# A change to a kernel

A Trainium2 kernel in raw Bass. Each change is traced through the code before it is run; then its result is given, and at the end why.

## The inputs

From the reference program:

~~~python
kernel_name = 'mk_gnn_ffn_d1_gnn_r64_30b0cf'
~~~

The reference program's inputs, by name, type and shape:

~~~text
x: float32 [20000, 512]
src: int32 [10000]
dst: int32 [10000]
L0_gnn_Wl0: float32 [512, 512]
L0_gnn_bl0: float32 [512]
L0_gnn_Wr0: float32 [512, 512]
L0_gnn_br0: float32 [512]
L0_gnn_att0: float32 [4, 128]
L0_gnn_bias0: float32 [512]
L0_gnn_Wl1: float32 [512, 512]
L0_gnn_bl1: float32 [512]
L0_gnn_Wr1: float32 [512, 512]
L0_gnn_br1: float32 [512]
L0_gnn_att1: float32 [4, 128]
L0_gnn_bias1: float32 [512]
L0_ffn_gfc1_w: float32 [512, 512]
L0_ffn_gfc1_b: float32 [512]
L0_ffn_gfc2_w: float32 [8, 512]
L0_ffn_gfc2_b: float32 [8]
L0_ffn_W1: float32 [32, 512]
L0_ffn_b1: float32 [32]
L0_ffn_W2: float32 [512, 32]
L0_ffn_b2: float32 [512]
L0_ffn_ln_g: float32 [512]
L0_ffn_ln_b: float32 [512]
L0_ffn_tv_W1: float32 [8, 32, 512]
L0_ffn_tv_b1: float32 [8, 32]
L0_ffn_tv_W2: float32 [8, 512, 32]
L0_ffn_tv_b2: float32 [8, 512]
L0_ffn_tv_ln_g: float32 [8, 512]
L0_ffn_tv_ln_b: float32 [8, 512]
~~~

## The kernel

This version passes the check below. Parts that the changes do not touch are left out, as marked.

~~~python
import numpy as np
from contextlib import ExitStack
import concourse.bass as bass
from concourse import mybir
F32 = mybir.dt.float32
F32R = mybir.dt.float32r
BF16 = mybir.dt.bfloat16
I32 = mybir.dt.int32
U32 = mybir.dt.uint32
ALU = mybir.AluOpType
ACT = mybir.ActivationFunctionType
AX = mybir.AxisListType
P = 128
D = 512
H = 4
C = D // H
KC = D // P
F = 32
FS = 3 * F + 2
NE = 8
SLOPE = 0.2
# ... lines 22 to 28 left out
TAIL = 9
WARM = 6
LEAD = 7
R = 18
OWN, SRC = 0, 1
XR = 8
# ... lines 35 to 41 stand in the diff
GX = 9
OR = 6
FY = 8
RT = 5
VR = 12
def pipeline(n, steps):
    for k in range(-max(a for _, a in steps), n):
        for step, ahead in steps:
            if 0 <= k + ahead < n:
                step(k + ahead)
def need(eng, sem, value):
    if value > 0:
        eng.wait_ge(sem, value)
def chunks(ap):
    return ap.rearrange("p (c n) -> p c n", c=KC)
def heads(ap):
    return ap.rearrange("p (h c) -> p h c", h=H)
def bcast(row):
    return row.rearrange("(a d) -> a d", a=1).to_broadcast([P, row.shape[0]])
def as_row(row):
    return row.rearrange("(a d) -> a d", a=1)
# ... lines 63 to 70 left out
def group(nc, c, name, products, **rings):
    s = {p: c.enter_context(nc.semaphore(f"{name}_{p}")) for p in products.split()}
    for p, n in rings.items():
        s[p] = [c.enter_context(nc.semaphore(f"{name}_{p}{u}")) for u in range(n)]
    c.callback(lambda: clear(nc, [q for v in s.values() for q in (v if type(v) is list else [v])]))
    return s
def build(nc, x, xT, xT_rest, src, dst, w, out):
    N, E = x.shape[0], src.shape[0]
    n_tiles = -(-N // P)
    n_full, n_rest = divmod(N, P)
    e_full, e_rest = divmod(E, P)
    e_tiles = e_full + (e_rest > 0)
    T = e_tiles
    W = T + len(group_sizes(T))
# ... lines 85 to 91 stand in the diff
    nT_table = nc.dram_tensor("nT_table", [-(-n_tiles // GT), P, KC, GT * P], F32, kind="Internal")
    with ctx:
        g = dict(N=N, E=E, n_tiles=n_tiles, n_full=n_full, n_rest=n_rest, e_full=e_full, e_rest=e_rest, e_tiles=e_tiles, T=T,
                 w=w, x=x, xT=xT, xT_rest=xT_rest, src=src, dst=dst, rows=rows, touched=touched, ordered=ordered, trails=trails,
                 out=out, nT_table=nT_table)
        g["ident"] = sb("ident", [P, P])
# ... lines 98 to 100 left out
        g["whi"], g["wlo"] = sb("whi", [P, KC, D], F32R), sb("wlo", [P, KC, D], F32R)
        g["node_slot"] = sb("node_slot", [P, n_tiles], I32)
        g["gathered"] = [ctx.enter_context(nc.semaphore(f"gathered{u}")) for u in range(R)]
        g["gathered_before"] = [0] * R
# ... lines 105 to 107 left out
        g["banks"] = [ctx.enter_context(nc.psum_tensor(f"bank{i}", [P, D], F32)) for i in range(8)]
        gnn = ExitStack()
        def sb(name, shape, dt=F32):
            return gnn.enter_context(nc.sbuf_tensor(name, shape, dt))
        g["wr"] = sb("wr", [P, KC, D])
        g["att"] = [sb(f"v_att{l}", [P, D]) for l in range(2)]
        g["shift"] = [sb(f"v_shift{l}", [P, D]) for l in range(2)]
# ... lines 115 to 133 left out
        with ExitStack() as c:
            def sb(name, shape, dt=F32):
                return c.enter_context(nc.sbuf_tensor(name, shape, dt))
# ... lines 137 to 146 left out
def transform_first(nc, g):
    N, E, T, w = g["N"], g["E"], g["T"], g["w"]
    n_tiles, n_full, n_rest = g["n_tiles"], g["n_full"], g["n_rest"]
# ... lines 150 to 153 left out
    A = n_tiles
    psL, psH = banks[0:3], [banks[3][:, 0:A], banks[3][:, 256:256 + A]]
# ... lines 156 to 163 left out
    def size(t):
        return P if t < n_full else n_rest
# ... lines 166 to 169 left out
    with ExitStack() as c:
        def sb(name, shape, dt=F32):
            return c.enter_context(nc.sbuf_tensor(name, shape, dt))
# ... lines 173 to 176 left out
        row = sb("t0_row", [P, DR, 2, D])
# ... lines 178 to 187 left out
        before = sb("before", [P, P])
# ... lines 189 to 201 left out
        s = group(nc, c, "t0", "wl_loaded w_mean w_centred w_high w_low wr_loaded vectors_loaded att_loaded edges_loaded "
# ... lines 203 to 205 left out
                  loaded=XR, loaded_T=TR, stored=DR)
        block = c.enter_context(nc.Block(no_gpsimd_drain=True))
        @block.sync
        def _(sp):
            sp.dma_start(wl[:, :, :], weight_view(w["Wl0"])).then_inc(s["wl_loaded"], 16)
            def load(t):
                r, u = size(t), t % XR
                need(sp, s["normed"], t - XR + 1)
                sp.dma_start(xin[0:r, u, :], x[t * P:t * P + r, :]).then_inc(s["loaded"][u], 16)
# ... lines 215 to 221 left out
            def store(t):
                r, u = size(t), t % DR
                sp.wait_ge(s["normed"], t + 1)
                sp.wait_ge(s["left"], t + 1)
                sp.dma_start(table[t * P:t * P + r, :, :], row[0:r, u, :, :]).then_inc(s["stored"][u], 16)
            pipeline(n_tiles, [(load, 9), (load_T, 8), (store, 0)])
            for u in range(DR):
                sp.wait_ge(s["stored"][u], 16 * len(range(u, n_tiles, DR)))
        @block.gpsimd
        def _(pool):
            pool.memset(ident[:, :], 1.0).then_inc(s["zeroed"], 1)
            pool.memset(earlier[:, :], 1.0).then_inc(s["zeroed"], 1)
            pool.memset(before[:, :], 1.0).then_inc(s["zeroed"], 1)
            pool.memset(src_i[:, :], 0).then_inc(s["zeroed"], 1)
            pool.memset(dst_i[:, :], N).then_inc(s["zeroed"], 1)
# ... lines 237 to 239 left out
            pool.memset(pad[:, 0:P * T - E, 0:1], N).then_inc(s["zeroed"], 1)
# ... lines 241 to 270 left out
        def _(act):
# ... lines 272 to 279 left out
            act.dma_start(g["shift"][0][:, :], bcast(w["bl0"])).then_inc(s["vectors_loaded"], 16)
            act.dma_start(add_bias[:, :], bcast(w["bias0"])).then_inc(s["vectors_loaded"], 16)
            act.wait_ge(s["w_centred"], 1)
            act.copy(whi[:, :, :], wl[:, :, :]).then_inc(s["w_high"], 1)
            act.dma_start(g["wr"][:, :, :], weight_view(w["Wr0"])).then_inc(s["wr_loaded"], 16)
            for l in range(2):
                act.dma_start(g["att"][l][:, :], bcast(w[f"att{l}"])).then_inc(s["att_loaded"], 16)
            def root(t):
                r, m = size(t), mv[0:size(t), t % MR, :]
                act.wait_ge(s["aggregated"], t + 1)
                act.activation(m[:, 1:2], m[:, 1:2], ACT.Sqrt, bias=eps[0:r, :]).then_inc(s["scale"], 1)
# ... lines 291 to 296 left out
            def high(t):
# ... lines 298 to 300 left out
                act.copy(hi[:, b, :, 0:r], xTin[:, t % TR, :, 0:r]).then_inc(s["high"], 1)
# ... lines 302 to 309 left out
            act.wait_ge(s["wr_loaded"], 16)
            act.wait_ge(s["att_loaded"], 32)
        @block.vector
        def _(dve):
            linked = 0
            def link(ins):
                nonlocal linked
                linked += 1
                ins.then_inc(s["chain"], 1)
                dve.wait_ge(s["chain"], linked)
# ... lines 320 to 335 left out
            dve.wait_ge(s["vectors_loaded"], 32)
            link(dve.tensor_tensor(g["shift"][0][:, :], g["shift"][0][:, :], add_bias[:, :], ALU.add))
# ... lines 338 to 342 left out
            def measure(t):
                r, u, b = size(t), t % XR, t % 2
                dve.wait_ge(s["loaded"][u], 16 * (t // XR + 1))
# ... lines 346 to 349 left out
            def invert(t):
                m = mv[0:size(t), t % MR, :]
                dve.wait_ge(s["scale"], t + 1)
# ... lines 353 to 355 left out
            def low(t):
                r, b = size(t), t % 2
                dve.wait_ge(s["high"], t + 1)
                need(dve, s["multiplied"], t - 1)
                dve.tensor_tensor(lo[:, b, :, 0:r], xTin[:, t % TR, :, 0:r], hi[:, t % 3, :, 0:r].bitcast(F32),
                                  ALU.subtract).then_inc(s["low"], 1)
            def left(t):
                r, u, m = size(t), t % DR, mv[0:size(t), t % MR, :]
                dve.wait_ge(s["multiplied"], t + 1)
                need(dve, s["stored"][u], 16 * (t // DR))
                dve.scalar_tensor_tensor(row[0:r, u, 1, :], psL[t % 3][0:r, :], m[:, 1:2], g["shift"][0][0:r, :],
                                         ALU.mult, ALU.add).then_inc(s["left"], 1)
            def one_hots(t):
                if t < hist_tiles:
# ... lines 370 to 372 left out
                    dve.tensor_tensor(of_hi[:, a:b, :], count[:, 0:A].unsqueeze(1).to_broadcast([P, b - a, A]),
                                      hi_f[:, a:b].unsqueeze(2).to_broadcast([P, b - a, A]), ALU.is_equal).then_inc(s["one_hots"], 1)
# ... lines 375 to 408 left out
            def derive(t):
# ... lines 410 to 420 left out
                dve.tensor_copy(tail[:, :], dest[:, T:T + 1].to_broadcast([P, P])).then_inc(s["tail_spread"], 1)
# ... lines 422 to 426 left out
                a, at = 0, 0
                for n in group_sizes(T):
# ... lines 429 to 431 left out
                    a, at = a + H * (n + 1), at + n
# ... lines 433 to 447 left out
        def _(pe):
# ... lines 449 to 454 left out
            def multiply(t):
                r, ps = size(t), psL[t % 3]
                pe.wait_ge(s["low"], t + 1)
                need(pe, s["left"], t - 2)
                multiply_split(pe, ps[0:r, :], hi[:, t % 3, :, 0:r], lo[:, t % 2, :, 0:r], whi, wlo).then_inc(s["multiplied"], 1)
# ... lines 460 to 469 left out
            def offset_sums(t):
                if t == OFFSETS:
                    pe.wait_ge(s["hist_copied"], 1)
                    for n in range(2):
                        pe.matmul(psO[:, 0:A], before[:, :], hist[:, n, :], start=(n == 0), stop=(n == 1))
# ... lines 475 to 494 left out
                if t == DERIVE:
                    pe.wait_ge(s["tail_spread"], 1)
                    pe.transpose(psO[:, 0:P], tail[:, :], ident[:, :]).then_inc(s["tail_row"], 1)
            pipeline(n_tiles, [(digits_across, 6), (look_up, 4), (multiply, 2), (histogram, 0), (offset_sums, 0), (tails_across, 0)])
def edge_signals(nc, c, layer):
# ... lines 500 to 508 stand in the diff
    same_w, gap_w = g["same_w"], g["gap_w"]
    ident, banks, whi, wlo = g["ident"], g["banks"], g["whi"], g["wlo"]
    psT, psR, psW, psA, psN = banks[0:2], banks[2:4], banks[4], banks[5], banks[5:8]
    halves = table[:, :, :].rearrange("n a d -> (n a) d")
    whole = table[:, :, :].rearrange("n a d -> n (a d)")
    places = touched[:, :].rearrange("(p t) d -> p t d", p=P)
    following = "Wl1" if layer == 0 else "gfc1T"
# ... lines 516 to 520 left out
    def span(i):
        a = H * (first[i] + i)
        return a, a + H * (sizes[i] + 1)
    def columns(buf, i):
        a, b = span(i)
        return heads(buf[:, a:b])
    def columns2(buf, i):
        a, b = span(i)
        return buf[:, :, a:b].rearrange("p a (h n) -> p a h n", h=H)
# ... lines 530 to 552 left out
        if t - WR < near:
            need(eng, s["summed"], t - WR + 1)
        else:
            eng.wait_ge(s["near_added"], t - WR - near + 1)
    def due(k, at):
        return [t for t in range(T) if at[t] == k]
# ... lines 559 to 565 stand in the diff
        acc = sb("acc", [P, AR, D])
        root_bias = sb("root_bias", [33, D], F32R)
        lg = sb("lg", [P, 2, H * W])
        top, total = sb("top", [P, H * W]), sb("total", [P, H * W])
        peak, inv = (sb(k, [P, H * (top_size + 1)]) for k in ("peak", "inv"))
        picked2 = sb("picked2", [P, 2, H])
        trail = sb("trail", [P, 2, H])
        best, gain, sums, scale4 = (sb(k, [P, H]) for k in ("best", "gain", "sums", "scale4"))
        raw = w1[:, 0:KC, :]
        brow = w2[0:33, 0:2, :]
        first_row, joined = w1[:, 0, :], w1[:, 1, :]
        others = z[:, 0, :, :].rearrange("p a d -> p (a d)").rearrange("p (q b h) -> p q b h", q=P, b=2)
        share, weigh_s = heads(z[:, 1, 0, :]), heads(z[:, 1, 1, :])
        share_T = heads(z[:, 2, 0, :])
        picked = nT[:, :, :, :].rearrange("p b c n -> p (b c n)")[:, 0:2 * H * T].rearrange("p (a h t) -> p a h t", a=2, h=H)
        got, got0 = g["gathered"], list(g["gathered_before"])
        w_added, w0 = g["w_added"], [layer * 16 * len(range(2 * u, T - TAIL, WR)) for u in range(WR // 2)]
        for t in range(T):
            g["gathered_before"][t % R] += 32
        late = [t for t in range(T) if sum_at[t] >= T]
        @block.sync
        def _(sp):
            for q in (0, 32):
                sp.dma_start(brow[q:q + 1, 0, :], as_row(w[f"br{layer}"])).then_inc(s["b_loaded"], 16)
                sp.dma_start(brow[q:q + 1, 1, :], as_row(w[f"bias{layer}"])).then_inc(s["b_loaded"], 16)
            sp.dma_start(raw, weight_view(w[following])).then_inc(s["w_loaded"], 16)
            def store(t):
                u = t % AR
                sp.wait_ge(s["summed"], t + 1)
                sp.dma_start(places[:, t, :], acc[:, u, :]).then_inc(s["stored"][u], 16)
# ... lines 596 to 605 left out
        def _(pool):
            def gather(t):
                u = t % R
                need(pool, s["weighted"], t - R + 1)
                pool.indirect_dma_start(ring[:, u, 0:2, :].rearrange("p a d -> p (a d)"), None, whole,
                                        bass.IndirectOffsetOnAxis(g["dst_row"][:, t:t + 1].bitcast(U32), 0)).then_inc(got[u], 16)
                pool.indirect_dma_start(ring[:, u, 2, :], None, halves,
                                        bass.IndirectOffsetOnAxis(g["src_row"][:, t:t + 1].bitcast(U32), 0)).then_inc(got[u], 16)
            def add_own(t):
                if t % 2 == 0 or t >= near:
                    return
                b = (t - 1) % WR
# ... lines 618 to 623 stand in the diff
            for k in range(-LEAD, steps):
                if 0 <= k + 1 < T:
                    product_own(k + 1)
                for t in due(k, added_at):
                    add_own(t)
                if 0 <= k + LEAD < T:
                    gather(k + LEAD)
            pool.wait_ge(s["cleared"], 1)
            for u in range(AR):
                pool.wait_ge(s["stored"][u], 16 * len(range(u, T, AR)))
# ... lines 634 to 639 left out
            pool.wait_ge(g["join_stored"], 16 * (layer + 1))
        @block.scalar
        def _(act):
# ... lines 643 to 648 left out
            def exps(t):
# ... lines 650 to 654 left out
                act.activation(lg[:, :, a:b], lg[:, :, a:b], ACT.Exp).then_inc(s["exps"], 1)
            def weigh(t):
                i, u, b = group_of[t], t % R, t % WR
                act.wait_ge(s["shares"], i + 1)
# ... lines 659 to 673 left out
            act.activation(share, share, ACT.Exp).then_inc(s["share_exps"], 1)
            act.activation(gain[:, :], gain[:, :], ACT.Exp).then_inc(s["share_exps"], 1)
            act.wait_ge(s["share_T"], 1)
            act.copy(share_T, heads(psW[:, :])).then_inc(s["share_copied"], 1)
        @block.vector
        def _(dve):
            linked = 0
            def link(ins):
                nonlocal linked
                linked += 1
                ins.then_inc(s["chain"], 1)
                dve.wait_ge(s["chain"], linked)
# ... lines 686 to 693 left out
            dve.tensor_tensor(root_bias[32:33, :], brow[32:33, 0, :], root_bias[32:33, :].bitcast(F32),
                              ALU.subtract).then_inc(s["ready"], 1)
            dve.wait_ge(s["w_high"], 1)
            dve.tensor_tensor(wlo[:, :, :], raw, whi[:, :, :].bitcast(F32), ALU.subtract).then_inc(s["w_low"], 1)
            def pair_sums(t):
                u, b = t % R, t % ZR
# ... lines 700 to 719 stand in the diff
                if not is_last(t):
                    return
                i = group_of[t]
                at, n = first[i], sizes[i]
# ... lines 724 to 729 stand in the diff
                                       ALU.add))
                link(dve.tensor_tensor(m, lg[:, OWN, a:b], lg[:, SRC, a:b], ALU.max))
                link(dve.tensor_tensor_scan(m, gap_w[:, a:b], m, -BIG, ALU.add, ALU.max))
                link(dve.tensor_tensor_scan(back(top, a, b), back(gap_w, a + 1, b + 1), m[:, ::-1], -BIG, ALU.add, ALU.max))
                dve.tensor_tensor(lg[:, :, a:b], lg[:, :, a:b], top[:, a:b].unsqueeze(1).to_broadcast([P, 2, b - a]),
                                  ALU.subtract).then_inc(s["bottom"], 1)
            def sums_up(t):
# ... lines 737 to 741 left out
                carry = columns2(lg, i)[:, SRC, :, 0]
                dve.wait_ge(s["exps"], i + 1)
                if i:
                    link(dve.tensor_tensor(carry, carry, columns(total, i - 1)[:, :, sizes[i - 1]], ALU.mult))
                link(dve.tensor_tensor(q, lg[:, OWN, a:b], lg[:, SRC, a:b], ALU.add))
                link(dve.tensor_tensor_scan(total[:, a:b], same_w[:, a:b], q, 0.0, ALU.mult, ALU.add))
                link(dve.tensor_tensor_scan(v[:, ::-1], back(gap_w, a + 1, b + 1), back(total, a, b), -BIG, ALU.add, ALU.max))
                link(dve.reciprocal(v, v))
                dve.tensor_tensor(lg[:, :, a:b], lg[:, :, a:b], v.unsqueeze(1).to_broadcast([P, 2, b - a]),
                                  ALU.mult).then_inc(s["shares"], 1)
            def weigh_too(t):
                i, u, b = group_of[t], t % R, t % WR
# ... lines 754 to 761 stand in the diff
                    dve.wait_ge(w_added[b // 2], w0[b // 2] + 16 * (t // WR + 1))
                    added = w1[:, b, :]
                else:
                    dve.wait_ge(s["near_added"], t - near + 1)
                    added = psN[t % 3][:, :]
                need(dve, s["stored"][t % AR], 16 * (t // AR))
                if t == 0:
                    dve.tensor_copy(acc[:, 0, :], added).then_inc(s["summed"], 1)
                elif group_of[t] == group_of[t - 1]:
                    dve.wait_ge(s["summed"], t)
                    dve.scalar_tensor_tensor(acc[:, t % AR, :], acc[:, (t - 1) % AR, :], same[:, t:t + 1], added,
                                             ALU.mult, ALU.add).then_inc(s["summed"], 1)
                else:
                    carried = columns2(lg, group_of[t])[:, SRC, :, 0]
                    dve.wait_ge(s["summed"], t)
                    for h in range(H):
                        last = dve.scalar_tensor_tensor(acc[:, t % AR, h * C:(h + 1) * C], acc[:, (t - 1) % AR, h * C:(h + 1) * C],
# ... lines 779 to 790 left out
            for k in range(-3, T):
# ... lines 792 to 797 left out
                if k == T - 1:
                    dve.wait_ge(s["shares"], NC)
# ... lines 800 to 822 left out
            dve.tensor_tensor(share, share, best[:, :].unsqueeze(2).to_broadcast([P, H, P]), ALU.subtract).then_inc(s["share_in"], 1)
# ... lines 824 to 832 left out
            dve.wait_ge(g["row_fetched"], 16 * (layer + 1))
# ... lines 834 to 843 left out
        def _(pe):
            def transposes(t):
                u = t % R
                pe.wait_ge(got[u], got0[u] + 32 * (t // R + 1))
# ... lines 848 to 851 left out
            def roots(t):
# ... lines 853 to 859 left out
                pe.matmul(psR[b][:, :], bias_ones[:, :], root_bias[:, :], start=False, stop=True).then_inc(s["root"], 1)
            def add_near(t):
                b = t % WR
                pe.wait_ge(s["weighted"], t + 1 - helped_to(t))
                need(pe, s["weighted_too"], helped_to(t))
                if t >= near + 3:
                    pe.wait_ge(s["summed"], t - 2)
                pe.matmul(psN[t % 3][:, :], ident[:, :], w1[:, b, :], start=True, stop=False)
                pe.matmul(psN[t % 3][:, :], ident[:, :], w2[:, b, :], start=False, stop=True).then_inc(s["near_added"], 1)
            pipeline(T, [(transposes, 5), (roots, 4)])
# ... lines 870 to 872 left out
            for h in range(H):
# ... lines 874 to 877 left out
            for h in range(H):
                last = pe.matmul(psA[:, h * C:(h + 1) * C], share_T[:, h, :], acc[:, (T - 1) % AR, h * C:(h + 1) * C],
# ... lines 880 to 883 left out
    while sum(sizes) < T - sum(LAST):
        sizes.append(min(G, T - sum(LAST) - sum(sizes)))
    return sizes + list(LAST)
def fetch_over(pool, g, layer, to, t, r, sem):
    pool.indirect_dma_start(to, None, g["touched"][layer][:, :],
# ... lines 889 to 895 stand in the diff
    n_tiles, n_full, n_rest = g["n_tiles"], g["n_full"], g["n_rest"]
    before, table = g["rows"][0], g["rows"][1]
    ident, whi, wlo, banks = g["ident"], g["whi"], g["wlo"], g["banks"]
    psT, psL = banks[0:3], banks[3:6]
    def size(t):
        return P if t < n_full else n_rest
    with ExitStack() as c:
        def sb(name, shape, dt=F32):
            return c.enter_context(nc.sbuf_tensor(name, shape, dt))
        add_bias = sb("add_bias1", [P, D])
# ... lines 906 to 912 stand in the diff
        @block.sync
        def _(sp):
            def load(t):
                r, u = size(t), t % VR
                need(sp, s["features"], t - VR + 1)
# ... lines 918 to 924 stand in the diff
                sp.wait_ge(s["stored"][u], 16 * len(range(u, n_tiles, VR)))
        @block.gpsimd
        def _(pool):
            def fetch(t):
# ... lines 929 to 950 stand in the diff
            shift = g["shift"][1]
# ... lines 952 to 967 stand in the diff
                dve.wait_ge(s["high"], t + 1)
                need(dve, s["multiplied"], t - 1)
                dve.tensor_tensor(lo[:, b, :, 0:r], chunks(psT[t % 3][:, :])[:, :, 0:r], hi[:, t % 3, :, 0:r].bitcast(F32),
                                  ALU.subtract).then_inc(s["low"], 1)
# ... lines 972 to 979 stand in the diff
                r, b = size(t), t % 3
                pe.wait_ge(s["features"], t + 1)
                need(pe, s["low"], t - 2)
                for cc in range(KC):
                    last = pe.transpose(psT[b][:, cc * P:cc * P + r], row[0:r, t % VR, 0, cc * P:(cc + 1) * P], ident[0:r, 0:r])
                last.then_inc(s["transposed"], 1)
            def multiply(t):
                r, ps = size(t), psL[t % 3]
                pe.wait_ge(s["low"], t + 1)
                need(pe, s["left"], t - 2)
                multiply_split(pe, ps[0:r, :], hi[:, t % 3, :, 0:r], lo[:, t % 2, :, 0:r], whi, wlo).then_inc(s["multiplied"], 1)
            pipeline(n_tiles, [(transposes, 5), (multiply, 2)])
# ... lines 992 to 997 left out
def gate_signals(nc, c):
    return group(nc, c, "g", "b_loaded x1 stats aggregated scale inverted offset normed transposed high low multiplied units "
              "summed weights_set norms_loaded norm_merged norms shifted", loaded=GX, stored=OR, stored_T=2)
def gate(nc, g, inputs, s, block):
    N, w, x = g["N"], g["w"], g["x"]
    n_tiles, n_full, n_rest = g["n_tiles"], g["n_full"], g["n_rest"]
    before, out, nT_table = g["rows"][1], g["out"], g["nT_table"]
# ... lines 1005 to 1007 left out
    def size(t):
        return P if t < n_full else n_rest
    def width(q):
        return min(N - q * GT * P, GT * P)
    with ExitStack() as c:
        def sb(name, shape, dt=F32):
            return c.enter_context(nc.sbuf_tensor(name, shape, dt))
        unit_bias = sb("g_unit_bias", [P, KC])
        freed = g["turned"][:, :, :, :].rearrange("p u c n -> p (u c n)")
        xin, vin = (freed[:, k * GX * D:(k + 1) * GX * D].rearrange("p (u d) -> p u d", u=GX) for k in range(2))
        x1 = sb("g_x1", [P, XR, D])
        nrm = sb("g_nrm", [P, 2, D])
        shifted = sb("g_shifted", [P, OR, D])
# ... lines 1021 to 1026 left out
        unit_sums = sb("g_unit_sums", [P, KC, groups])
        replaced, replaced0 = g["gathered"], list(g["gathered_before"])
        for t in range(n_tiles):
            g["gathered_before"][t % GX] += 16
        @block.sync
        def _(sp):
# ... lines 1033 to 1039 stand in the diff
                sp.wait_ge(s["shifted"], t + 1)
                sp.dma_start(out[t * P:t * P + r, :], shifted[0:r, u, :]).then_inc(s["stored"][u], 16)
            def store_T(t):
                q, last = divmod(t, GT)
                if last == GT - 1 or t == n_tiles - 1:
                    n = width(q)
                    sp.wait_ge(s["high"], t + 1)
                    sp.dma_start(nT_table[q, :, :, 0:n], nT[:, q % 2, :, 0:n]).then_inc(s["stored_T"][q % 2], 16)
            pipeline(n_tiles, [(load, 14), (store, 1), (store_T, 3)])
            inputs["load"](sp)
        @block.gpsimd
        def _(pool):
            def fetch(t):
                r, u = size(t), t % GX
                pool.wait_ge(s["loaded"][u], 32 * (t // GX + 1))
                fetch_over(pool, g, 1, vin[0:r, u, :], t, r, replaced[u])
            pipeline(n_tiles, [(fetch, 0)])
        @block.scalar
        def _(act):
            act.dma_start(unit_bias[:, :], w["gfc1_b"]).then_inc(s["b_loaded"], 16)
            for rows in inputs["norm_rows"]:
                act.dma_start(rows[0][0:1, :], as_row(w[rows[1]])).then_inc(s["norms_loaded"], 16)
                act.dma_start(rows[0][1:NE + 1, :], w["tv_" + rows[1]]).then_inc(s["norms_loaded"], 16)
# ... lines 1063 to 1065 left out
            def root(t):
                r, m = size(t), mv[0:size(t), t % MR, :]
                act.wait_ge(s["aggregated"], t + 1)
                act.activation(m[:, 1:2], m[:, 1:2], ACT.Sqrt, bias=eps[0:r, :]).then_inc(s["scale"], 1)
# ... lines 1070 to 1076 left out
            def high(t):
# ... lines 1078 to 1080 left out
                at = (t % GT) * P
                act.copy(hi[:, q % 3, :, at:at + r], chunks(psT[b][:, :])[:, :, 0:r])
                need(act, s["stored_T"][q % 2], 16 * (q // 2))
                act.copy(nT[:, q % 2, :, at:at + r], chunks(psT[b][:, :])[:, :, 0:r]).then_inc(s["high"], 1)
            def relu(t):
                q, cc = divmod(t, GT)
                m, n = q * KC + cc, width(q)
                act.wait_ge(s["multiplied"], m + 1)
# ... lines 1089 to 1097 left out
        def _(dve):
            def residual(t):
                r, u = size(t), t % GX
                dve.wait_ge(replaced[u], replaced0[u] + 16 * (t // GX + 1))
                need(dve, s["normed"], t - XR + 1)
                dve.tensor_tensor(x1[0:r, t % XR, :], xin[0:r, u, :], vin[0:r, u, :], ALU.add).then_inc(s["x1"], 1)
# ... lines 1104 to 1110 left out
            def invert(t):
                r, m = size(t), mv[0:size(t), t % MR, :]
                dve.wait_ge(s["scale"], t + 1)
# ... lines 1114 to 1116 left out
            def shift(t):
                r, u = size(t), t % OR
                need(dve, s["stored"][u], 16 * (t // OR))
                dve.tensor_tensor(shifted[0:r, u, :], x1[0:r, t % XR, :], g["ln_b"][0:r, :], ALU.add).then_inc(s["shifted"], 1)
            def low(t):
                r, b, q = size(t), t % 3, t // GT
                dve.wait_ge(s["high"], t + 1)
                at = (t % GT) * P
                dve.tensor_tensor(lo[:, q % 3, :, at:at + r], chunks(psT[b][:, :])[:, :, 0:r],
                                  hi[:, q % 3, :, at:at + r].bitcast(F32), ALU.subtract).then_inc(s["low"], 1)
# ... lines 1127 to 1135 left out
            dve.tensor_reduce(g["unit_sum"][:, :], unit_sums[:, :, :], AX.X, ALU.add).then_inc(s["summed"], 1)
        @block.tensor
        def _(pe):
# ... lines 1139 to 1148 left out
            def multiply(t):
                q, cc = divmod(t, GT)
                m, n, b, cols = q * KC + cc, width(q), q % 3, slice(cc * P, (cc + 1) * P)
                pe.wait_ge(s["low"], min(q * GT + GT, n_tiles))
# ... lines 1153 to 1157 left out
                last.then_inc(s["multiplied"], 1)
            pe.wait_ge(s["weights_set"], 2)
            pe.wait_ge(s["norms_loaded"], 64)
            for n, rows in enumerate(inputs["norm_rows"]):
                need(pe, s["norms"], n)
                pe.matmul(psN[:, :], norm_weights[:, :], rows[0][:, :], start=True, stop=True).then_inc(s["norm_merged"], 1)
# ... lines 1164 to 1167 left out
def merge_inputs(nc, c, signals, w, g):
    w1m, b1m = g["w1m"], g["b1m"]
    def sb(name, shape):
        return c.enter_context(nc.sbuf_tensor(name, shape, F32))
# ... lines 1172 to 1178 left out
    high = c.enter_context(nc.sbuf_tensor("w2_high", [FS, D], F32R))
# ... lines 1180 to 1182 left out
    loaded = signals["loaded"]
    loads = KC + 3 + 4 * 3 + 2 * 2
    def load(sp):
        for cc in range(KC):
            sp.dma_start(tv1[:, cc, :, :], w["tv_W1T"][cc * P:(cc + 1) * P, :, :]).then_inc(loaded, 16)
        sp.dma_start(w1m[:, :, 0, :], w["W1T"].rearrange("(c p) f -> p c f", p=P)).then_inc(loaded, 16)
        for q in range(0, 3 * F, F):
            sp.dma_start(tv2[q:q + F, :, :], w["tv_W2T"]).then_inc(loaded, 16)
            sp.dma_start(w2m[q:q + F, :], w["W2T"]).then_inc(loaded, 16)
            sp.dma_start(tvb1[q:q + F, :], w["tv_b1T"]).then_inc(loaded, 16)
            sp.dma_start(b1m[q:q + F, :], w["b1"].rearrange("(f a) -> f a", a=1)).then_inc(loaded, 16)
        for q in (3 * F, 3 * F + 1):
            sp.dma_start(tv2[q:q + 1, :, :], w["tv_b2"].rearrange("(a e) d -> a e d", a=1)).then_inc(loaded, 16)
            sp.dma_start(w2m[q:q + 1, :], w["b2"].rearrange("(a d) -> a d", a=1)).then_inc(loaded, 16)
        sp.dma_start(gfc2T[:, :, :], w["gfc2T"].rearrange("(c p) e -> p c e", p=P)).then_inc(loaded, 16)
        sp.dma_start(gfc2b[:, :], bcast(w["gfc2_b"])).then_inc(loaded, 16)
    return dict(tv1=tv1, w2m=w2m, tv2=tv2, tvb1=tvb1, gfc2T=gfc2T, gfc2b=gfc2b, norm_rows=norm_rows, load=load,
                high=high, is_low=is_low, gv=gv, spread=spread, b1_gain=b1_gain, b1_terms=b1_terms,
                loaded=loaded, all_loaded=16 * loads)
def merge_signals(nc, c):
    return group(nc, c, "m", "loaded spread product gated chain flags first_ready second_ready")
def merge(nc, g, inputs, s, gating, block):
    banks, unit_sum, n_nodes = g["banks"], g["unit_sum"], g["N"]
    tv1, w2m, tv2, tvb1, gfc2T, gfc2b, loaded, all_loaded = (inputs[k] for k in (
        "tv1", "w2m", "tv2", "tvb1", "gfc2T", "gfc2b", "loaded", "all_loaded"))
    high, is_low, spread, gv, b1_gain, b1_terms = (inputs[k] for k in ("high", "is_low", "spread", "gv", "b1_gain", "b1_terms"))
# ... lines 1209 to 1219 left out
    def _(pe):
        pe.wait_ge(loaded, all_loaded)
# ... lines 1222 to 1225 left out
        last.then_inc(s["product"], 1)
    @block.vector
    def _(dve):
        n = 0
        def link(ins):
            nonlocal n
            n += 1
            ins.then_inc(s["chain"], 1)
            dve.wait_ge(s["chain"], n)
# ... lines 1235 to 1237 left out
        dve.wait_ge(loaded, all_loaded)
        dve.wait_ge(s["product"], 1)
# ... lines 1240 to 1255 left out
def ffn(nc, out, g, s, merging, gating, block):
    N, nT_table = g["N"], g["nT_table"]
    n_tiles, n_full, n_rest = g["n_tiles"], g["n_full"], g["n_rest"]
# ... lines 1259 to 1263 left out
    def size(t):
        return P if t < n_full else n_rest
# ... lines 1266 to 1270 left out
    with ExitStack() as c:
        def sb(name, shape):
            return c.enter_context(nc.sbuf_tensor("f_" + name, shape, F32))
# ... lines 1274 to 1294 left out
        def _(pool):
# ... lines 1296 to 1299 left out
            for u in range(OR):
                pool.wait_ge(gating["stored"][u], 16 * len(range(u, n_tiles, OR)))
# ... lines 1302 to 1305 left out
        def _(dve):
            def low_units(t):
                def step(q):
                    n, b, low = width(q), q % 2, slice(F, 2 * F)
                    dve.wait_ge(s["units"], q + 1)
                    dve.tensor_scalar(full[low, b, 0:n], psH[b][low, 0:n], b1m[low, 0:1], 0.0, ALU.add, ALU.max).then_inc(s["full"], 1)
# ... lines 1312 to 1322 left out
            def invert(t):
                m = mv[0:size(t), t % MR, :]
                dve.wait_ge(s["scale"], t + 1)
# ... lines 1326 to 1328 left out
            def scale(t):
# ... lines 1330 to 1334 left out
        def _(act):
            def units(t):
                def step(q):
# ... lines 1338 to 1340 left out
                    act.activation(hidden[0:3 * F, b, 0:n], psH[b][0:3 * F, 0:n], ACT.Relu, bias=b1m[:, 0:1]).then_inc(s["units"], 1)
                group_at(t, step)
            def root(t):
                r, m = size(t), mv[0:size(t), t % MR, :]
                act.wait_ge(s["aggregated"], t + 1)
                act.activation(m[:, 1:2], m[:, 1:2], ACT.Sqrt, bias=eps[0:r, :]).then_inc(s["scale"], 1)
            def centre(t):
# ... lines 1348 to 1351 left out
                act.activation(y[0:r, u, :], psO[t % FO][0:r, :], ACT.Identity, scale=m[:, 1:2], bias=m[:, 0:1]).then_inc(s["centred"], 1)
            act.wait_ge(merging["first_ready"], 2)
            for u in range(OR):
                act.wait_ge(gating["stored"][u], 16 * len(range(u, n_tiles, OR)))
            pipeline(n_tiles, [(centre, 3), (root, 5), (units, 11)])
        @block.tensor
        def _(pe):
# ... lines 1359 to 1368 left out
            def second(t):
                r, q, at, ps = size(t), t // GT, (t % GT) * P, psO[t % FO]
# ... lines 1371 to 1415 left out
~~~

## The check

Each version is built for the chip and then run in the instruction-level simulator with its race detector on. The run must end, and the outputs must be finite and agree with the reference within bounds. A version can fail by a data race, a semaphore race, a deadlock, NaN or inf, wrong values, a read of memory that it has not written, or a refusal by the build. The simulator fills memory that was never written with NaN and refuses most reads of bytes that still belong to an earlier tile.

## Change 1, to the kernel above

~~~diff
--- before.py
+++ after.py
@@ -35,7 +35,8 @@
 TR = 4
 DR = 5
 MR = 8
-AR = 6
+AR = (6, 5)
+SPLIT = (False, True)
 WR = 6
 ZR = 3
 GT = 4
@@ -85,7 +86,7 @@
     ctx = ExitStack()
     def sb(name, shape, dt=F32):
         return ctx.enter_context(nc.sbuf_tensor(name, shape, dt))
-    rows = [nc.dram_tensor(f"rows{l}", [N, 2, D], F32, kind="Internal") for l in range(2)]
+    rows = [nc.dram_tensor(f"rows{l}", [N, 2, D + H * l], F32, kind="Internal") for l in range(2)]
     touched = [nc.dram_tensor(f"touched{l}", [P * T, D], F32, kind="Internal") for l in range(2)]
     ordered = nc.dram_tensor("ordered", [P * T + T, 2], I32, kind="Internal")
     trails = [nc.dram_tensor(f"trails{l}", [P, 2 * H], F32, kind="Internal") for l in range(2)]
@@ -500,9 +501,12 @@
     return group(nc, c, f"e{layer}", "w_loaded w_high w_low b_loaded chain ready transposed featT root z leaky product product_own logit "
               "bottom exps shares weighted weighted_too near_added summed trail_set trail_stored others_loaded "
               "share_exps share_sums share_in share_T share_copied shared joined cleared",
-              stored=AR)
+              stored=AR[layer])
+def globals_of(layer):
+    return AR[layer], SPLIT[layer]
 def edge_pass(nc, layer, g, s, block):
-    T, w = g["T"], g["w"]
+    T, w, AR, split = g["T"], g["w"], globals_of(layer)[0], globals_of(layer)[1]
+    DX = D + H * split
     table, touched, trails = g["rows"][layer], g["touched"][layer], g["trails"][layer]
     att, wr, bias_ones = g["att"][layer], g["wr"], g["bias_ones"]
     same, gap, start_gap, first_end = (g[k] for k in ("same", "gap", "start_gap", "first_end"))
@@ -559,7 +563,7 @@
     with ExitStack() as c:
         def sb(name, shape, dt=F32):
             return c.enter_context(nc.sbuf_tensor(f"{name}_e{layer}", shape, dt))
-        ring = sb("ring", [P, R, 3, D])
+        ring = sb("ring", [P, R, 3, DX])
         nT = sb("nT", [P, 2, KC, P])
         z = sb("z", [P, ZR, 2, D])
         w1, w2 = sb("w1", [P, WR, D]), sb("w2", [P, WR, D])
@@ -618,6 +622,8 @@
                 pool.wait_ge(s["weighted"], t + 1)
                 pool.dma_start(w1[:, b:b + 2, :], w2[:, b:b + 2, :], accum_op=ALU.add).then_inc(w_added[b // 2], 16)
             def product_own(t):
+                if split:
+                    return
                 b = t % ZR
                 pool.wait_ge(s["leaky"], t + 1)
                 pool.tensor_tensor(z[:, b, 0, :], z[:, b, 0, :], att[:, :], ALU.mult).then_inc(s["product_own"], 1)
@@ -700,20 +706,29 @@
                 dve.wait_ge(got[u], got0[u] + 32 * (t // R + 1))
                 dve.wait_ge(s["root"], t + 1)
                 need(dve, s["logit"], t - ZR + 1)
-                dve.tensor_tensor(z[:, b, :, :], psR[t % 2][:, :].unsqueeze(1).to_broadcast([P, 2, D]), ring[:, u, 1:3, :],
+                dve.tensor_tensor(z[:, b, :, :], psR[t % 2][:, :].unsqueeze(1).to_broadcast([P, 2, D]), ring[:, u, 1:3, 0:D],
                                   ALU.add).then_inc(s["z"], 1)
             def leaky(t):
                 b = t % ZR
                 dve.wait_ge(s["z"], t + 1)
+                if split:
+                    dve.scalar_tensor_tensor(z[:, b, :, :], z[:, b, :, :], 0.0, att[:, :].unsqueeze(1).to_broadcast([P, 2, D]),
+                                             ALU.max, ALU.mult).then_inc(s["leaky"], 1)
+                    return
                 dve.scalar_tensor_tensor(z[:, b, :, :], z[:, b, :, :], SLOPE, z[:, b, :, :], ALU.mult, ALU.max).then_inc(s["leaky"], 1)
             def product(t):
+                if split:
+                    return
                 b = t % ZR
                 dve.wait_ge(s["leaky"], t + 1)
                 dve.tensor_tensor(z[:, b, 1, :], z[:, b, 1, :], att[:, :], ALU.mult).then_inc(s["product"], 1)
             def logits(t):
                 b, i = t % ZR, group_of[t]
-                dve.wait_ge(s["product"], t + 1)
-                dve.wait_ge(s["product_own"], t + 1)
+                if split:
+                    dve.wait_ge(s["leaky"], t + 1)
+                else:
+                    dve.wait_ge(s["product"], t + 1)
+                    dve.wait_ge(s["product_own"], t + 1)
                 dve.tensor_reduce(columns2(lg, i)[:, :, :, t - first[i] + 1], z[:, b, :, :].rearrange("p a (h c) -> p a h c", h=H), AX.X,
                                   ALU.add).then_inc(s["logit"], 1)
             def peaks(t):
@@ -724,6 +739,10 @@
                 a, b = span(i)
                 l, m = columns2(lg, i), peak[:, 0:b - a]
                 dve.wait_ge(s["logit"], t + 1)
+                if split:
+                    u = at % R
+                    link(dve.tensor_tensor(l[:, :, :, 1:], l[:, :, :, 1:],
+                                           ring[:, u:u + n, 1:3, D:DX].rearrange("p n a h -> p a h n"), ALU.add))
                 if i:
                     dve.tensor_scalar(l[:, SRC, :, 0], columns(top, i - 1)[:, :, sizes[i - 1]], gap[:, at:at + 1], None, ALU.add)
                 link(dve.tensor_tensor(l[:, OWN, :, 1:], l[:, OWN, :, 1:], start_gap[:, at:at + n].unsqueeze(1).to_broadcast([P, H, n]),
@@ -754,8 +773,8 @@
                 shares = columns2(lg, i)[:, :, :, t - first[i] + 1].unsqueeze(3).to_broadcast([P, 2, H, C])
                 dve.wait_ge(s["shares"], i + 1)
                 need_weights_free(dve, t)
-                dve.tensor_tensor(heads(w1[:, b, :]), heads(ring[:, u, 2, :]), shares[:, SRC, :, :], ALU.mult)
-                dve.tensor_tensor(heads(w2[:, b, :]), heads(ring[:, u, 1, :]), shares[:, OWN, :, :], ALU.mult).then_inc(s["weighted_too"], 1)
+                dve.tensor_tensor(heads(w1[:, b, :]), heads(ring[:, u, 2, 0:D]), shares[:, SRC, :, :], ALU.mult)
+                dve.tensor_tensor(heads(w2[:, b, :]), heads(ring[:, u, 1, 0:D]), shares[:, OWN, :, :], ALU.mult).then_inc(s["weighted_too"], 1)
             def accumulate(t):
                 b = t % WR
                 if t < near:
@@ -889,7 +908,7 @@
                             bass.IndirectOffsetOnAxis(g["node_slot"][0:r, t:t + 1].bitcast(U32), 0),
                             bounds_check=P * g["T"] - 1, oob_is_err=False).then_inc(sem, 16)
 def second_signals(nc, c):
-    return group(nc, c, "t1", "vectors_loaded shifted wr_loaded negative exps features transposed high low multiplied left",
+    return group(nc, c, "t1", "vectors_loaded shifted wr_loaded negative exps features transposed high low multiplied left attended left_att",
               loaded=VR, stored=VR)
 def transform_second(nc, g, s, block):
     N, w = g["N"], g["w"]
@@ -906,7 +925,9 @@
         vin = sb("vin", [P, VR, D])
         mn = sb("mn", [P, 4, D])
         hi, lo = sb("t1_hi", [P, 3, KC, P], F32R), sb("t1_lo", [P, 2, KC, P], F32R)
-        row = sb("t1_row", [P, VR, 2, D])
+        row = sb("t1_row", [P, VR, 2, D + H])
+        att_low = sb("t1_att_low", [P, D])
+        by_att = sb("t1_by_att", [P, 2, D])
         replaced, replaced0 = g["gathered"], list(g["gathered_before"])
         for t in range(n_tiles):
             g["gathered_before"][t % VR] += 16
@@ -918,7 +939,7 @@
                 sp.dma_start(vin[0:r, u, :], before[t * P:t * P + r, 1, :]).then_inc(s["loaded"][u], 16)
             def store(t):
                 r, u = size(t), t % VR
-                sp.wait_ge(s["left"], t + 1)
+                sp.wait_ge(s["left_att"], t + 1)
                 sp.dma_start(table[t * P:t * P + r, :, :], row[0:r, u, :, :]).then_inc(s["stored"][u], 16)
             pipeline(n_tiles, [(load, 11), (store, 0)])
             for u in range(VR):
@@ -929,22 +950,32 @@
                 r, u = size(t), t % VR
                 pool.wait_ge(s["loaded"][u], 16 * (t // VR + 1))
                 fetch_over(pool, g, 0, vin[0:r, u, :], t, r, replaced[u])
-            pipeline(n_tiles, [(fetch, 0)])
+            def attend(t):
+                r, b = size(t), t % 2
+                pool.wait_ge(s["left"], t + 1)
+                need(pool, s["left_att"], t - 1)
+                pool.tensor_tensor(by_att[0:r, b, :], row[0:r, t % VR, 1, 0:D], att_low[0:r, :], ALU.mult).then_inc(s["attended"], 1)
+            pipeline(n_tiles, [(fetch, 8), (attend, 0)])
         @block.scalar
         def _(act):
             act.dma_start(g["shift"][1][:, :], bcast(w["bl1"])).then_inc(s["vectors_loaded"], 16)
             act.dma_start(add_bias[:, :], bcast(w["bias1"])).then_inc(s["vectors_loaded"], 16)
             act.dma_start(g["wr"][:, :, :], weight_view(w["Wr1"])).then_inc(s["wr_loaded"], 16)
+            def negative(t):
+                r, u, b = size(t), t % VR, t % 4
+                act.wait_ge(replaced[u], replaced0[u] + 16 * (t // VR + 1))
+                need(act, s["features"], t - 3)
+                act.activation(mn[0:r, b, :], vin[0:r, u, :], ACT.Relu, scale=-1.0).then_inc(s["negative"], 1)
             def exps(t):
                 r, b = size(t), t % 4
                 act.wait_ge(s["negative"], t + 1)
-                act.activation(mn[0:r, b, :], mn[0:r, b, :], ACT.Exp).then_inc(s["exps"], 1)
+                act.activation(mn[0:r, b, :], mn[0:r, b, :], ACT.Exp, scale=-1.0).then_inc(s["exps"], 1)
             def high(t):
                 r, b = size(t), t % 3
                 act.wait_ge(s["transposed"], t + 1)
                 need(act, s["multiplied"], t - 2)
                 act.copy(hi[:, b, :, 0:r], chunks(psT[b][:, :])[:, :, 0:r]).then_inc(s["high"], 1)
-            pipeline(n_tiles, [(high, 4), (exps, 7)])
+            pipeline(n_tiles, [(high, 4), (exps, 7), (negative, 8)])
             act.wait_ge(s["wr_loaded"], 16)
         @block.vector
         def _(dve):
@@ -952,16 +983,16 @@
             dve.wait_ge(s["vectors_loaded"], 32)
             dve.tensor_tensor(shift[:, :], shift[:, :], add_bias[:, :], ALU.add).then_inc(s["shifted"], 1)
             dve.wait_ge(s["shifted"], 1)
-            def negative(t):
-                r, u, b = size(t), t % VR, t % 4
-                dve.wait_ge(replaced[u], replaced0[u] + 16 * (t // VR + 1))
-                need(dve, s["features"], t - 3)
-                dve.tensor_scalar(mn[0:r, b, :], vin[0:r, u, :], 0.0, None, ALU.min).then_inc(s["negative"], 1)
+            dve.memset(row[:, :, 0, D:], 0.0)
+            dve.tensor_scalar(att_low[:, :], g["att"][1][:, :], SLOPE, None, ALU.mult).then_inc(s["shifted"], 1)
+            dve.wait_ge(s["shifted"], 2)
+            dve.tensor_scalar(g["att"][1][:, :], g["att"][1][:, :], 1.0 - SLOPE, None, ALU.mult).then_inc(s["shifted"], 1)
             def features(t):
                 r, u, b = size(t), t % VR, t % 4
                 dve.wait_ge(s["exps"], t + 1)
+                dve.wait_ge(replaced[u], replaced0[u] + 16 * (t // VR + 1))
                 need(dve, s["stored"][u], 16 * (t // VR))
-                dve.scalar_tensor_tensor(row[0:r, u, 0, :], mn[0:r, b, :], -1.0, vin[0:r, u, :], ALU.add,
+                dve.scalar_tensor_tensor(row[0:r, u, 0, 0:D], mn[0:r, b, :], -1.0, vin[0:r, u, :], ALU.add,
                                          ALU.max).then_inc(s["features"], 1)
             def low(t):
                 r, b = size(t), t % 2
@@ -972,8 +1003,13 @@
             def left(t):
                 r, u = size(t), t % VR
                 dve.wait_ge(s["multiplied"], t + 1)
-                dve.tensor_tensor(row[0:r, u, 1, :], psL[t % 3][0:r, :], shift[0:r, :], ALU.add).then_inc(s["left"], 1)
-            pipeline(n_tiles, [(low, 3), (features, 6), (left, 1), (negative, 8)])
+                dve.tensor_tensor(row[0:r, u, 1, 0:D], psL[t % 3][0:r, :], shift[0:r, :], ALU.add).then_inc(s["left"], 1)
+            def left_att(t):
+                r, u = size(t), t % VR
+                dve.wait_ge(s["attended"], t + 1)
+                dve.tensor_reduce(row[0:r, u, 1, D:], by_att[0:r, t % 2, :].rearrange("p (h c) -> p h c", h=H), AX.X,
+                                  ALU.add).then_inc(s["left_att"], 1)
+            pipeline(n_tiles, [(low, 5), (features, 8), (left, 3), (left_att, 1)])
         @block.tensor
         def _(pe):
             def transposes(t):
@@ -1033,7 +1069,7 @@
             def load(t):
                 r, u = size(t), t % GX
                 need(sp, s["x1"], t - GX + 1)
-                sp.dma_start(vin[0:r, u, :], before[t * P:t * P + r, 1, :]).then_inc(s["loaded"][u], 16)
+                sp.dma_start(vin[0:r, u, :], before[t * P:t * P + r, 1, 0:D]).then_inc(s["loaded"][u], 16)
                 sp.dma_start(xin[0:r, u, :], x[t * P:t * P + r, :]).then_inc(s["loaded"][u], 16)
             def store(t):
                 r, u = size(t), t % OR
~~~

### Trace

1. Hunks in order.
- Constants: `AR = (6, 5)`, `SPLIT = (False, True)`.
- `rows[1]` becomes [N, 2, 516]; `rows[0]` stays [N, 2, 512].
- `edge_signals` uses `stored=AR[layer]`; `edge_pass` takes local `AR`, `split` and `DX` (512 or 516).
- `ring` becomes [P, 18, 3, DX].
- `product_own` and `product` emit nothing when split.
- `pair_sums` reads `ring[..., 0:D]`; split `leaky` is max(z, 0)·att; split `logits` waits on `leaky`.
- Split `peaks` adds `ring[:, u:u+n, 1:3, D:DX]` into `lg`.
- `weigh_too` reads `0:D`.
- `second_signals` gains `attended` and `left_att`.
- `t1_row` is 516 wide; `att_low` and `by_att` are new.
- The SP `store` waits on `left_att`.
- Pool gains `attend`; its pipeline is (fetch 8, attend 0).
- `negative` moves to ACT as Relu(-x); Exp gets scale -1; the pipeline is (high 4, exps 7, negative 8).
- DVE gains a memset of `row[:, :, 0, D:]`, `att_low`, a rescale of `att[1]`, and `left_att`; its pipeline becomes (low 5, features 8, left 3, left_att 1).
- Gate `load` reads `0:D`.

2. Arithmetic. Does the split keep the logits? Leaky(z) = 0.2z + 0.8·relu(z). `att[1]` becomes 0.8·att and `att_low` is 0.2·att. The linear part is 0.2·att·(root + left). The left term travels in columns D:. The root term is common to all edges of one destination, own and source alike, so it cancels in the softmax. Also exp(-relu(-x)) = exp(min(x, 0)), so `features` is unchanged. The algebra holds.

3. Order of the DVE preamble. `att_low` is written with `shifted` reaching 2, and `dve.wait_ge(s["shifted"], 2)` precedes the overwrite of `att[1]`, which closes the write-after-read. Pool `attend` reads `att_low` after `left`, which DVE issues after that wait. The memset carries no increment, but it precedes `att_low` on the in-order DVE queue, and the SP store waits on the much later `left_att`.

4. Is there a cycle in the `transform_second` pipelines? The orders per trip k are:
- DVE: low(k+5), features(k+8), left(k+3), left_att(k+1).
- ACT: high(k+4), exps(k+7), negative(k+8).
- PE: transposes(k+5), multiply(k+2).
- Pool: fetch(k+8), attend(k).
- SP: load(k+11), store(k).

On ACT, high(t) is at trip t-4 and exps(t+2) at trip t-5. On DVE, features(t+2) is at trip t-6, before low(t) at trip t-5. So high(t) needs transposes(t), which needs features(t) from DVE trip t-8 and `low` ≥ t-2, meaning low(t-3) from DVE trip t-8. Both precede low(t). features(t+3) follows low(t) on DVE and needs exps(t+3), which follows high(t) on ACT; that order is consistent.

high(t) also needs multiply(t-3). That needs low(t-3) and left(t-6), from DVE trips t-8 and t-9, both earlier. left(t) at DVE trip t-3 needs multiply(t) at PE trip t-2, behind transposes(t+3). That needs features(t+3) (DVE trip t-5) and low(t) (trip t-5). No cycle forms here.

5. Pool against DVE. left_att(t) at DVE trip t-1 needs attend(t) at Pool trip t, which sits behind fetch(t+8). fetch(t+8) needs load(t+8) at SP trip t-3. That load needs `features` ≥ t-3 and sits behind store(t-4), which needs left_att(t-4); both are earlier on DVE. attend(t) needs left(t) (DVE trip t-3) and `left_att` ≥ t-1, meaning left_att(t-2) at trip t-3.

features(j) at DVE trip j-8 needs fetch(j) at Pool trip j-8, behind attend(j-9). That needs left(j-9) (trip j-12) and left_att(j-11). features(j) also needs store(j-12), which needs left_att(j-12) at trip j-13. negative(j) needs features(j-4). Each of these chains leads back to an earlier DVE trip, so the phase ends.

6. Rings in `transform_second`.
- `by_att[t % 2]` is rewritten by attend(t) after left_att(t-2), through `need(pool, s["left_att"], t - 1)`.
- `row[u, 1, 0:D]` is rewritten by left(t+12) after features(t+12) waited on `stored[u]`, which follows left_att(t), which follows attend(t).
- `vin` is reloaded after features(t-12), which follows exps and so negative(t-12).
- `mn` is guarded by `features` ≥ t-3.
- On a short last tile only rows 0:r are written and stored.

These accesses are ordered by the lines named.

7. Edge pass with `AR` 5. The store, `accumulate` and the final waits all use the local `AR`. `need(dve, s["stored"][t % AR], 16 * (t // AR))` matches the five semaphores. Removing `product` and `product_own` drops their `leaky` waits, and `logits` takes one instead. `pair_sums` still waits on `logit` ≥ t-2 for `z`.

8. The new read in `peaks`: do the slots `u:u + n` stay inside R = 18? That depends on the group sizes (from G, LAST and T); the values of G and LAST are left out. The slice fits when every group start `at % 18` plus n is at most 18. Group sizes that do not align with 18 would run past the ring. The printed lines do not settle it.

The timing of the read is ordered. The data was gathered before `pair_sums` waited on `got[u]`. The slot is regathered only after `weighted` ≥ t-17, and `weigh` waits on `shares`, which follows `peaks` through `bottom` and `exps`. The operand has free dims a, h, n with steps 516, 1 and 1548, matching `l[:, :, :, 1:]` as [2, H, n]. Both inputs start at partition 0. `link` orders the add before the next reader of `l[:, OWN]`.

9. Readers of the wider ring that the diff leaves alone. The gathers move 1032 and 516 elements, matching `whole` and `halves` of the 516-wide table. The bodies of the PE `transposes`, the ACT `weigh` and the join that fills `first_row` are left out. If `weigh` used `heads(ring[:, u, 2, :])` as `weigh_too` formerly did, the heads would be 129 wide against 128 for `w1`. Slices per head, `h * C:(h + 1) * C`, would be unaffected. No printed line shows a mismatch.

10. Space. `ring` grows by 18·3·4·4 = 864 B. `acc` shrinks by 2048 B in layer 1, a net saving. `transform_second` adds 12·2·16 = 384 B, plus 2048 B and 4096 B, giving 6528 B. The total cannot be formed from the printed lines.

11. Legality. Pool `attend` uses SBUF only. The ACT Relu with an immediate scale is an ordinary activation, and Relu is in the set with Exp. The split `scalar_tensor_tensor` has a broadcast second input with two free dims and an immediate scalar.

12. Weighing. The printed lines show no cycle, no unordered access and correct algebra. The riskiest new accesses are Pool's read of `row[.., 1, 0:D]`, closed by `pool.wait_ge(s["left"], t + 1)` and the store's wait on `left_att`, and the ring read in `peaks`, closed by the `shares` then `weighted` chain. What stays open is the wrap of `u:u + n`, the unseen ring readers, and space, each of which would most likely be a build refusal. The forecast is a pass.

Verdict before the run: it passes the check (chance of passing: 57 in 100).

### Result

The version passed the check. It also gave the right result on a Trainium2 chip.

## Why change 1 passed

A near version read memory that it had not written, or went out of bounds:

~~~text
RuntimeError: Attempt to read data for sbuf tensor t1_row (id: 95) accessed memory that's potentially conflicting with
  - ring_e0 (line 565, 
~~~

From that version to this one:

~~~diff
--- before.py
+++ after.py
@@ -984,4 +984,5 @@
             dve.tensor_tensor(shift[:, :], shift[:, :], add_bias[:, :], ALU.add).then_inc(s["shifted"], 1)
             dve.wait_ge(s["shifted"], 1)
+            dve.memset(row[:, :, 0, D:], 0.0)
             dve.tensor_scalar(att_low[:, :], g["att"][1][:, :], SLOPE, None, ALU.mult).then_inc(s["shifted"], 1)
             dve.wait_ge(s["shifted"], 2)
~~~

The change widens `t1_row` to `[P, VR, 2, D + H]`, 516 columns in both halves, while the SP `store` still copies `row[0:r, u, :, :]` whole. Every column therefore needs a writer. `features` fills half 0 at `0:D`, `left` fills half 1 at `0:D`, and `left_att` fills half 1 at `D:`. The four columns `row[:, :, 0, D:]` have one writer, `dve.memset(row[:, :, 0, D:], 0.0)`, issued once for all 12 slots.

The near version lacks that line. Its message names a read of `t1_row` whose bytes still belong to `ring_e0`, the ring of the earlier layer 0 edge pass. The message does not name the instruction; among the printed lines, `store` is the only read that covers those columns. The deciding rule is the check's and the message's: the simulator refuses most reads of bytes still owned by an earlier tile, and it refused this one.

The memset carries no increment, but `dve.wait_ge(s["shifted"], 2)` waits on the next DVE instruction, and `store` waits on `left_att`, which DVE issues later.

Those columns reach `ring[:, u, 0, D:DX]` by the gather, while `peaks` reads only `1:3, D:DX`. The stale bytes would likely not alter a chip result (not run).

The trace in hindsight. Step 3 touched the deciding line, tracing the order from the memset to the store's wait on `left_att`, but no step said that the memset is the sole writer of `row[:, :, 0, D:]` under a full-width store. Step 12 named two other accesses as the riskiest. Steps 8, 9 and 10 rested on left-out lines: the group sizes behind `u:u + n`, the unseen readers of the wider `ring`, and the space total. The pass, and the right result on the chip, settle all three for these inputs.

To carry over. When an SBUF tile is widened and a DMA still copies its whole row, list a writer for every column of every half, including padding that no computation uses, and check that the write is ordered before the first store.
